# Tensor-engine placement of the attention-score matmuls for the last batches of the pipeline

A Trainium2 kernel in raw Bass, reviewed for correctness before it was run.

## The reference

~~~python
import numpy as np
import jax
import jax.numpy as jnp
def _softmax(x, axis=-1):
    return jax.nn.softmax(x, axis=axis)
def _gelu(x):
    return jax.nn.gelu(x, approximate=True)
def _silu(x):
    return jax.nn.silu(x)
def _sigmoid(x):
    return jax.nn.sigmoid(x)
def _layernorm(x, axis=-1, eps=1e-05):
    m = jnp.mean(x, axis=axis, keepdims=True)
    v = jnp.var(x, axis=axis, keepdims=True)
    return (x - m) / jnp.sqrt(v + eps)
def _scatter_add(tgt, idx, src, axis=0):
    return tgt.at[idx].add(src)
def _segment_sum(src, seg, n):
    return jax.ops.segment_sum(src, seg, n)
kernel_name = 'mk_adj_preln_d1_adj_r2_38cd06'
def setup_inputs(seed: int=0):
    np.random.seed(seed)
    _w = jnp.asarray
    def _rec_inputs():
        import jax
        import jax.numpy as jnp
        _gk = jax.random.key(seed)
        x = 7.22e-05 + 1 * jax.random.normal(jax.random.fold_in(_gk, 1), (128, 128, 512), jnp.float32)
        _a = jax.random.bernoulli(jax.random.fold_in(_gk, 2), 0.03125, (128, 128, 128))
        _a = jnp.logical_or(_a, jnp.swapaxes(_a, -1, -2))
        _a = jnp.logical_or(_a, jnp.eye(128, dtype=bool))
        _af = _a.astype(jnp.float32)
        _af = _af * jax.random.uniform(jax.random.fold_in(_gk, 3), (128, 128, 128), jnp.float32, 0.05, 4.42607)
        adj = _af
        return (x, adj)
    x, adj = _rec_inputs()
    def _L0_gnn_setup():
        import jax, jax.numpy as jnp
        import numpy as np
        NUM_HEADS = 16
        key = jax.random.key(seed)
        ks = jax.random.split(key, 7)
        B, N, D = (16, 256, 512)
        return {'x': jax.random.normal(ks[0], (B, N, D), dtype=jnp.float32), 'spatial_encoding': jax.random.normal(ks[1], (B, N, N), dtype=jnp.float32), 'edge_encoding': jax.random.normal(ks[2], (B, N, N), dtype=jnp.float32), 'Wq': jax.random.normal(ks[3], (D, D), dtype=jnp.float32) * D ** (-0.5), 'Wk': jax.random.normal(ks[4], (D, D), dtype=jnp.float32) * D ** (-0.5), 'Wv': jax.random.normal(ks[5], (D, D), dtype=jnp.float32) * D ** (-0.5), 'Wo': jax.random.normal(ks[6], (D, D), dtype=jnp.float32) * D ** (-0.5)}
    _L0_gnn_all = _L0_gnn_setup()
    _L0_gnn_in = {k: v for k, v in _L0_gnn_all.items() if k in ('Wq', 'Wk', 'Wv', 'Wo')}
    del _L0_gnn_all
    return {'x': x, 'adj': adj, 'L0_gnn_Wq': _L0_gnn_in['Wq'], 'L0_gnn_Wk': _L0_gnn_in['Wk'], 'L0_gnn_Wv': _L0_gnn_in['Wv'], 'L0_gnn_Wo': _L0_gnn_in['Wo']}
def reference(x, adj, L0_gnn_Wq, L0_gnn_Wk, L0_gnn_Wv, L0_gnn_Wo):
    import jax
    import jax.numpy as jnp
    def _L0_gnn_ref(x, spatial_encoding, edge_encoding, Wq, Wk, Wv, Wo):
        import jax, jax.numpy as jnp
        import numpy as np
        NUM_HEADS = 16
        B, N, D = x.shape
        H = NUM_HEADS
        hd = D // H
        scale = D ** (-0.5)
        def split_heads(t):
            return t.reshape(B, N, H, hd).transpose(0, 2, 1, 3)
        q = split_heads(x @ Wq.T)
        k = split_heads(x @ Wk.T)
        v = split_heads(x @ Wv.T)
        bias = (spatial_encoding + edge_encoding)[:, None]
        a = jnp.einsum('bhnd,bhmd->bhnm', q, k) * scale + bias
        row_nonzero = jnp.any(a != 0, axis=-1, keepdims=True)
        a = jnp.where(row_nonzero, a, -jnp.inf)
        p = jax.nn.softmax(a, axis=-1)
        p = jnp.where(jnp.isnan(p), 0.0, p)
        o = jnp.einsum('bhnm,bhmd->bhnd', p, v)
        o = o.transpose(0, 2, 1, 3).reshape(B, N, D)
        return o @ Wo.T
    h = jnp.maximum(_layernorm(x, axis=-1), 0.0)
    x = x + _L0_gnn_ref(h, adj, adj, L0_gnn_Wq, L0_gnn_Wk, L0_gnn_Wv, L0_gnn_Wo)
    return x
_drawn_inputs = setup_inputs
def setup_inputs(seed=0):
    import zlib
    import numpy as np
    out = dict(_drawn_inputs(seed))
    spreads = {}
    factors = {'L0_gnn_Wq': 2.917, 'L0_gnn_Wk': 2.876}
    for name, (base, spread) in spreads.items():
        noise = np.random.default_rng([zlib.crc32(name.encode()), seed]).standard_normal(out[name].shape)
        drawn = base * np.exp(spread * noise) if base else spread * noise
        out[name] = jnp.asarray(drawn.astype(out[name].dtype))
    for name, factor in factors.items():
        out[name] = (out[name] * factor).astype(out[name].dtype)
    return out
~~~

## The kernel before

This version passed the check below.

~~~python
from contextlib import ExitStack
import concourse.bass as bass
from concourse import mybir
ALU = mybir.AluOpType
ACT = mybir.ActivationFunctionType
AX = mybir.AxisListType
F32 = mybir.dt.float32
F32R = mybir.dt.float32r
P = 128
HEADS = 16
BODY = 4
LEAD = 5
EPS = 1e-5
class Batch:
    def __init__(self, base, offset):
        self.base, self.offset = base, offset
        self.ahead, self.place = divmod(offset, BODY)
        self.group = base + self.ahead
    def __add__(self, k):
        return Batch(self.base, self.offset + k)
    def __sub__(self, k):
        return Batch(self.base, self.offset - k)
    def count(self, per_batch, more=0):
        return self.base * (BODY * per_batch) + (self.offset * per_batch + more)
    def within(self, n):
        return not isinstance(self.base, int) or 0 <= BODY * self.base + self.offset < n
    @property
    def parity(self):
        return self.place % 2
    @property
    def pair_parity(self):
        return self.place // 2
    @property
    def of_pair(self):
        return self - self.parity
    @property
    def of_group(self):
        return self - self.place
def preln_graph_attention(nc, x, adj, wqT, wkT, wvT, woT, out):
    B, N, D = x.shape
    assert N == P and D % P == 0 and B % BODY == 0
    HD = D // HEADS
    KC = D // P
    R = P // HD
    assert HEADS == R * KC
    SCALE = float(D) ** -0.5
    PAIR = 2 * N
    BLK = 32
    Q = N // BLK
    MOVES = [(i, j) for i in range(Q) for j in range(Q)]
    MOVED = 16 * len(MOVES)
    FIRST, LAST = 1, B // BODY - 2
    ctx = ExitStack()
    def sb(name, shape, dt=F32):
        return ctx.enter_context(nc.sbuf_tensor(name, shape, dt))
    def sem(name):
        return ctx.enter_context(nc.semaphore(name))
    x_of = x.rearrange("(g s) n d -> g s n d", s=BODY)
    adj_of = adj.rearrange("(g s) n m -> g s n m", s=BODY)
    out_of = out.rearrange("(g s) n d -> g s n d", s=BODY)
    with ctx:
        W_NAMES = ("q", "k", "v", "o")
        w_hi = [sb(f"w_hi_{n}", [P, KC, D], F32R) for n in W_NAMES]
        w_lo = [sb(f"w_lo_{n}", [P, KC, D], F32R) for n in W_NAMES]
        xs = sb("xs", [P, 2, BODY, D])
        adjs = sb("adjs", [P, BODY, N])
        adj2 = sb("adj2", [P, 2, N])
        stats = sb("stats", [P, 2, 6])
        moments = sb("moments", [P, 2, 2])
        rstd = sb("rstd", [P, 2, 2])
        hn = sb("hn", [P, 2, D])
        h_hi = [sb(f"h_hi{i}", [P, KC, PAIR], F32R) for i in range(2)]
        h_lo = [sb(f"h_lo{i}", [P, KC, PAIR], F32R) for i in range(2)]
        qk = sb("qk", [P, 2, KC, 2, PAIR])
        vs = sb("vs", [P, BODY, D])
        a = sb("a", [P, HEADS, N])
        pr = sb("pr", [P, HEADS, N])
        blocks = [sb(f"blocks{i}", [P, Q, HEADS, BLK]) for i in range(2)]
        prT = [sb(f"prT{i}", [P, Q, HEADS, BLK]) for i in range(2)]
        negmax = sb("negmax", [P, 2, HEADS])
        absmax = sb("absmax", [P, 2, HEADS])
        sums = sb("sums", [P, 2, HEADS])
        inv = sb("inv", [P, HEADS])
        inv_live = sb("inv_live", [P, 2, HEADS])
        o_hi = sb("o_hi", [P, KC, N], F32R)
        o_lo = sb("o_lo", [P, KC, N], F32R)
        y = sb("y", [P, 2, D])
        ident = sb("ident", [P, P])
        consts = sb("consts", [P, 2])
        stage = [pr[:].rearrange("p h n -> p (h n)"), a[:].rearrange("p h n -> p (h n)"),
                 blocks[0][:].rearrange("p j h n -> p (j h n)"), prT[0][:].rearrange("p i h n -> p (i h n)")]
        quad = [ctx.enter_context(nc.psum_tensor(f"quad{r}", [P, KC, N], F32)) for r in range(R)]
        bank_a = ctx.enter_context(nc.psum_tensor("bank_a", [P, D], F32))
        bank_b = ctx.enter_context(nc.psum_tensor("bank_b", [P, D], F32))
        bank_c = ctx.enter_context(nc.psum_tensor("bank_c", [P, D], F32))
        bank_o = ctx.enter_context(nc.psum_tensor("bank_o", [P, KC, N], F32))
        bank_t = bank_b[:].rearrange("p (c n) -> p c n", c=KC)
        w_in = [sem(f"w_in{i}") for i in range(4)]
        w_high = sem("w_high")
        w_low = sem("w_low")
        x_in = [sem(f"x_in{i}") for i in range(BODY)]
        adj_in = [sem(f"adj_in{i}") for i in range(BODY)]
        out_done = [sem(f"out_done{i}") for i in range(2)]
        ident_set = sem("ident_set")
        const_set = sem("const_set")
        scores_ready = sem("scores_ready")
        qk_ready = sem("qk_ready")
        v_ready = sem("v_ready")
        oT_ready = sem("oT_ready")
        rows_ready = sem("rows_ready")
        hT_ready = sem("hT_ready")
        qk_saved = sem("qk_saved")
        v_saved = sem("v_saved")
        oT_high = sem("oT_high")
        hT_high = sem("hT_high")
        exps = sem("exps")
        normed_last = sem("normed_last")
        stats_done = sem("stats_done")
        moments_done = sem("moments_done")
        h_normed = sem("h_normed")
        biased = sem("biased")
        max_done = sem("max_done")
        abs_done = sem("abs_done")
        inv_done = sem("inv_done")
        inv_live_done = sem("inv_live_done")
        blocks_turned = sem("blocks_turned")
        oT_low = sem("oT_low")
        hT_low = sem("hT_low")
        y_done = sem("y_done")
        blocks_moved = [sem(f"blocks_moved{i}") for i in range(2)]
        adj_doubled = sem("adj_doubled")
        var_eps = sem("var_eps")
        rstd_done = sem("rstd_done")
        normed = sem("normed")
        block = ctx.enter_context(nc.Block())
        def x_ring(b, halves):
            return xs[:, halves[b.ahead % 2], b.place, :]
        def steps(eng, step, first=-LEAD, output_weight=None, uses_x_ring=False):
            for n in range(first, BODY * FIRST):
                if output_weight and n == -1:
                    output_weight(3)
                step(Batch(0, n), (0, 1))
            with eng.Fori(FIRST, LAST, 1) as g:
                halves = (eng.snap(g % 2), eng.snap(1 - g % 2)) if uses_x_ring else None
                for s in range(BODY):
                    step(Batch(g, s), halves)
            for n in range(BODY * LAST, B + 1):
                step(Batch(0, n), (0, 1))
        @block.sync
        def _(sp):
            def load_weight(i, src):
                sp.dma_start(stage[i].rearrange("p (c n) -> p c n", c=KC),
                             src.rearrange("(c p) n -> p c n", p=P)).then_inc(w_in[i], 16)
            def load_x(b, halves=(0, 1)):
                sp.dma_start(x_ring(b, halves), x_of[b.group, b.place]).then_inc(x_in[b.place], 16)
            def load_adj(b):
                sp.dma_start(adjs[:, b.place, :], adj_of[b.group, b.place]).then_inc(adj_in[b.place], 16)
            load_x(Batch(0, 0))
            load_x(Batch(0, 1))
            load_weight(0, wqT)
            load_weight(1, wkT)
            load_x(Batch(0, 2))
            load_x(Batch(0, 3))
            load_weight(2, wvT)
            for n in range(BODY):
                load_adj(Batch(0, n))
            load_weight(3, woT)
            for n in range(BODY, 2 * BODY):
                sp.wait_ge(stats_done, n - BODY + 1)
                load_x(Batch(0, n))
            for n in range(BODY, BODY + 2):
                sp.wait_ge(adj_doubled, n - BODY + 1)
                load_adj(Batch(0, n))
            def step(t, halves):
                if t.within(B):
                    sp.wait_ge(blocks_turned, t.count(2, 2))
                    if (t - 2).within(B):
                        sp.wait_ge(oT_ready, (t - 1).count(1))
                    for i, j in MOVES:
                        sp.dma_start(prT[t.parity][BLK * j:BLK * j + BLK, i, :, :],
                                     blocks[t.parity][BLK * i:BLK * i + BLK, j, :, :]
                                     ).then_inc(blocks_moved[t.parity], 16)
                u = t - 1
                if u.within(B):
                    sp.wait_ge(y_done, u.count(1, 1))
                    sp.dma_start(out_of[u.group, u.place], y[:, u.parity, :]).then_inc(out_done[u.parity], 16)
                    b = u + 2 * BODY
                    if b.within(B):
                        load_x(b, halves)
                b = t + (BODY + 2)
                if t.within(B) and b.within(B):
                    sp.wait_ge(adj_doubled, (b - BODY).count(1, 1))
                    load_adj(b)
            steps(sp, step, uses_x_ring=True)
            sp.wait_ge(out_done[0], 16 * (B // 2))
            sp.wait_ge(out_done[1], 16 * (B // 2))
        @block.tensor
        def _(pe):
            def product3(dst, hi_l, lo_l, hi_r, lo_r, chunks=range(KC)):
                for k in chunks:
                    pe.matmul(dst, hi_l(k), hi_r(k), start=(k == 0), stop=False)
                    pe.matmul(dst, hi_l(k), lo_r(k), start=False, stop=False)
                    last = pe.matmul(dst, lo_l(k), hi_r(k), start=False, stop=(k == KC - 1))
                return last
            def scores(b, chunks):
                if 0 in chunks:
                    pe.wait_ge(qk_saved, b.of_pair.count(2, 4))
                if 0 in chunks and (b - 1).within(B):
                    pe.wait_ge(biased, b.count(4))
                tok = slice(b.parity * N, b.parity * N + N)
                for c in chunks:
                    for r in range(R):
                        rows = slice(HD * r, HD * r + HD)
                        last = pe.matmul(quad[r][:, c, :], qk[rows, b.pair_parity, c, 0, tok],
                                         qk[rows, b.pair_parity, c, 1, tok], start=True, stop=True)
                if KC - 1 in chunks:
                    last.then_inc(scores_ready, 1)
            def qk_chunk(b, half, bank):
                c = 2 * b.parity + half
                hi, lo = h_hi[b.pair_parity], h_lo[b.pair_parity]
                cols = slice(P * c, P * c + P)
                for i in range(2):
                    if half == 0 and not (b - 1).within(B):
                        pe.wait_ge(w_low, i + 1)
                    last = product3(bank[:, i * PAIR:(i + 1) * PAIR],
                                    lambda k: w_hi[i][:, k, cols], lambda k: w_lo[i][:, k, cols],
                                    lambda k: hi[:, k, :], lambda k: lo[:, k, :])
                last.then_inc(qk_ready, 1)
            def step(t, _):
                b = t + 1
                if b.within(B):
                    scores(b, range(KC // 2) if (t + 3).within(B) else range(KC))
                u = t - 1
                b = t + 3
                if b.within(B):
                    pe.wait_ge(hT_low, b.of_pair.count(1, 2))
                    if (u - 1).within(B):
                        pe.wait_ge(y_done, u.count(1))
                    elif (b - 1).within(B):
                        pe.wait_ge(qk_saved, b.count(2, -1))
                    qk_chunk(b, 0, bank_a)
                if u.within(B):
                    pe.wait_ge(blocks_moved[u.parity], (u - u.parity).count(MOVED // 2, MOVED))
                    for c in range(KC):
                        for r in range(R):
                            f = P * c + HD * r
                            last = pe.matmul(bank_o[HD * r:HD * r + HD, c, :], vs[:, u.place, f:f + HD],
                                             prT[u.parity][:, :, KC * r + c, :], start=True, stop=True)
                    last.then_inc(oT_ready, 1)
                b = t + 1
                if b.within(B) and (t + 3).within(B):
                    scores(b, range(KC // 2, KC))
                b = t + 3
                if b.within(B):
                    if (t + LEAD - 1).within(B):
                        pe.wait_ge(hT_low, t.count(1, LEAD))
                    elif (b - 1).within(B):
                        pe.wait_ge(qk_saved, b.count(2))
                    qk_chunk(b, 1, bank_b)
                if u.within(B):
                    if not (u - 1).within(B):
                        pe.wait_ge(w_low, 4)
                    pe.wait_ge(oT_low, u.count(1, 1))
                    if (t + 3).within(B):
                        pe.wait_ge(qk_saved, (t + 3).count(2, 1))
                    else:
                        pe.wait_ge(y_done, u.count(1))
                    product3(bank_a[:], lambda k: o_hi[:, k, :], lambda k: o_lo[:, k, :],
                             lambda k: w_hi[3][:, k, :], lambda k: w_lo[3][:, k, :]).then_inc(rows_ready, 1)
                b = t + LEAD
                if b.within(B):
                    if not (b - 1).within(B):
                        pe.wait_ge(ident_set, 2)
                    pe.wait_ge(h_normed, b.count(1, 1))
                    if (t + 3).within(B):
                        pe.wait_ge(qk_saved, (t + 3).count(2, 2))
                    elif (b - 1).within(B):
                        pe.wait_ge(hT_low, b.count(1))
                    for k in range(KC):
                        last = pe.transpose(bank_t[:, k, :], hn[:, b.parity, P * k:P * k + P], ident[:])
                    last.then_inc(hT_ready, 1)
                b = t + 3
                if b.within(B):
                    if (b - 1).within(B):
                        pe.wait_ge(v_saved, b.count(1))
                    else:
                        pe.wait_ge(w_low, 3)
                    hi, lo = h_hi[b.pair_parity], h_lo[b.pair_parity]
                    tok = slice(b.parity * N, b.parity * N + N)
                    product3(bank_c[:], lambda k: hi[:, k, tok], lambda k: lo[:, k, tok],
                             lambda k: w_hi[2][:, k, :], lambda k: w_lo[2][:, k, :]).then_inc(v_ready, 1)
            steps(pe, step)
        @block.scalar
        def _(act):
            def exponentials(b, groups):
                for r in groups:
                    if r == 0 and not (b - 1).within(B):
                        act.wait_ge(w_low, len(W_NAMES))
                    if r == 0 and (b - 1).within(B):
                        act.wait_ge(blocks_turned, b.count(2))
                    if r % 2 == 0:
                        act.wait_ge(max_done, b.count(2, r // 2 + 1))
                    for c in range(KC):
                        i = KC * r + c
                        last = nc.scalar.activation(pr[:, i, :], a[:, i, :], ACT.Exp,
                                                    bias=negmax[:, b.parity, i:i + 1], scale=1.0,
                                                    accum_out=sums[:, b.parity, i:i + 1])
                    last.then_inc(exps, 1)
            def save_qk(b, half, bank):
                c = 2 * b.parity + half
                act.wait_ge(qk_ready, b.count(2, half + 1))
                nc.scalar.copy(qk[:, b.pair_parity, c, :, :].rearrange("p i n -> p (i n)"),
                               bank[:]).then_inc(qk_saved, 1)
            def normalise_last(b):
                act.wait_ge(inv_live_done, b.count(2, 2))
                for i in range(HEADS - KC, HEADS):
                    last = nc.scalar.mul(pr[:, i, :], pr[:, i, :], inv_live[:, b.parity, i:i + 1])
                last.then_inc(normed_last, 1)
            def high_hT(b):
                act.wait_ge(hT_ready, b.count(1, 1))
                tok = slice(b.parity * N, b.parity * N + N)
                nc.scalar.activation(h_hi[b.pair_parity][:, :, tok], bank_t, ACT.Relu).then_inc(hT_high, 1)
            def high_weight(i):
                act.wait_ge(w_in[i], 16)
                nc.scalar.copy(w_hi[i][:].rearrange("p c n -> p (c n)"), stage[i]).then_inc(w_high, 1)
            def step(t, _):
                if t.within(B):
                    exponentials(t, (3,))
                b = t + 2
                if b.within(B):
                    act.wait_ge(v_ready, b.count(1, 1))
                    nc.scalar.copy(vs[:, b.place, :], bank_c[:]).then_inc(v_saved, 1)
                if t.within(B):
                    normalise_last(t)
                b = t + 3
                if b.within(B):
                    save_qk(b, 0, bank_a)
                u = t - 1
                if u.within(B):
                    act.wait_ge(oT_ready, u.count(1, 1))
                    nc.scalar.copy(o_hi[:], bank_o[:]).then_inc(oT_high, 1)
                b = t + 3
                if b.within(B):
                    save_qk(b, 1, bank_b)
                b = t + 1
                if b.within(B):
                    exponentials(b, (0, 1))
                if (t + LEAD).within(B):
                    high_hT(t + LEAD)
                b = t + 1
                if b.within(B):
                    exponentials(b, (2,))
            high_hT(Batch(0, 0))
            high_weight(0)
            high_hT(Batch(0, 1))
            high_weight(1)
            high_weight(2)
            steps(act, step, first=2 - LEAD, output_weight=high_weight)
        @block.vector
        def _(dve):
            def low_weight(i):
                dve.wait_ge(w_high, i + 1)
                nc.vector.tensor_tensor(w_lo[i][:].rearrange("p c n -> p (c n)"), stage[i],
                                        w_hi[i][:].rearrange("p c n -> p (c n)").bitcast(F32),
                                        ALU.subtract).then_inc(w_low, 1)
            def statistics(b, halves):
                nc.vector.bn_stats(stats[:, b.parity, :], x_ring(b, halves)).then_inc(stats_done, 1)
            def aggregate(b):
                nc.vector.bn_aggr(moments[:, b.parity, :], stats[:, b.parity, :]).then_inc(moments_done, 1)
            def norm_rows(b, halves):
                dve.wait_ge(rstd_done, b.count(1, 1))
                if (b - 2).within(B):
                    dve.wait_ge(hT_ready, (b - 2).count(1, 1))
                nc.vector.tensor_scalar(hn[:, b.parity, :], x_ring(b, halves), moments[:, b.parity, 0:1],
                                        rstd[:, b.parity, 1:2], ALU.subtract, ALU.mult).then_inc(h_normed, 1)
            def low_hT(b):
                dve.wait_ge(hT_high, b.count(1, 1))
                tok = slice(b.parity * N, b.parity * N + N)
                nc.vector.scalar_tensor_tensor(out=h_lo[b.pair_parity][:, :, tok], in0=bank_t, scalar=0.0,
                                               in1=h_hi[b.pair_parity][:, :, tok].bitcast(F32),
                                               op0=ALU.max, op1=ALU.subtract).then_inc(hT_low, 1)
            def reciprocals(b, part):
                cols = slice(part * HEADS // 2, (part + 1) * HEADS // 2)
                dve.wait_ge(exps, b.count(4, 2 * part + 2))
                nc.vector.reciprocal(inv[:, cols], sums[:, b.parity, cols]).then_inc(inv_done, 1)
            def live_rows_only(b, part):
                cols = slice(part * HEADS // 2, (part + 1) * HEADS // 2)
                dve.wait_ge(abs_done, b.count(2, part + 1))
                dve.wait_ge(inv_done, b.count(2, part + 1))
                nc.vector.scalar_tensor_tensor(out=inv_live[:, b.parity, cols], in0=absmax[:, b.parity, cols],
                                               scalar=0.0, in1=inv[:, cols], op0=ALU.not_equal,
                                               op1=ALU.mult).then_inc(inv_live_done, 1)
            def turn_blocks(b, part):
                heads = slice(part * HEADS // 2, (part + 1) * HEADS // 2)
                dve.wait_ge(normed, b.count(3, part + 2))
                if part == 1:
                    dve.wait_ge(normed_last, b.count(1, 1))
                if part == 0 and (b - 2).within(B):
                    dve.wait_ge(blocks_moved[b.parity], (b - 2 - b.parity).count(MOVED // 2, MOVED))
                nc.vector.transpose(blocks[b.parity][:, :, heads, :].rearrange("p j h q -> p h j q"),
                                    pr[:, heads, :].rearrange("p h (j m) -> p h j m", j=Q)).then_inc(blocks_turned, 1)
            def biased_max(b, part):
                if part == 0:
                    dve.wait_ge(scores_ready, b.count(1, 1))
                    dve.wait_ge(adj_doubled, b.count(1, 1))
                    if (b - 1).within(B):
                        dve.wait_ge(exps, b.count(4))
                for r in (2 * part, 2 * part + 1):
                    nc.vector.scalar_tensor_tensor(
                        out=a[:, KC * r:KC * r + KC, :], in0=quad[r][:], scalar=SCALE,
                        in1=adj2[:, b.parity:b.parity + 1, :].to_broadcast([P, KC, N]),
                        op0=ALU.mult, op1=ALU.add).then_inc(biased, 1)
                heads = slice(part * HEADS // 2, (part + 1) * HEADS // 2)
                dve.wait_ge(biased, b.count(4, 2 * part + 2))
                nc.vector.tensor_reduce(negmax[:, b.parity, heads], a[:, heads, :], AX.X, ALU.max,
                                        negate=True).then_inc(max_done, 1)
            def row_absmax(b, part):
                heads = slice(part * HEADS // 2, (part + 1) * HEADS // 2)
                nc.vector.tensor_reduce(absmax[:, b.parity, heads], a[:, heads, :], AX.X, ALU.max,
                                        apply_absolute_value=True).then_inc(abs_done, 1)
            def step(t, halves):
                b = t + LEAD
                if t.within(B):
                    turn_blocks(t, 0)
                if b.within(B):
                    dve.wait_ge(x_in[b.place], b.of_group.count(4, 16))
                if t.within(B):
                    reciprocals(t, 1)
                if t.within(B):
                    live_rows_only(t, 1)
                if b.within(B):
                    statistics(b, halves)
                    dve.wait_ge(stats_done, b.count(1, 1))
                early = not (t + 3).within(B)
                b = t + 1
                if b.within(B) and early:
                    biased_max(b, 0)
                if t.within(B):
                    turn_blocks(t, 1)
                if (t + LEAD).within(B):
                    aggregate(t + LEAD)
                u = t - 1
                if u.within(B):
                    dve.wait_ge(oT_high, u.count(1, 1))
                    nc.vector.tensor_tensor(o_lo[:], bank_o[:], o_hi[:].bitcast(F32), ALU.subtract).then_inc(oT_low, 1)
                if (t + LEAD).within(B):
                    norm_rows(t + LEAD, halves)
                b = t + 1
                if b.within(B):
                    if not early:
                        biased_max(b, 0)
                    biased_max(b, 1)
                    row_absmax(b, 0)
                    reciprocals(b, 0)
                    live_rows_only(b, 0)
                    row_absmax(b, 1)
                if u.within(B):
                    dve.wait_ge(rows_ready, u.count(1, 1))
                    if (u - 2).within(B):
                        dve.wait_ge(out_done[u.parity], (u - 2 - u.parity).count(8, 16))
                    nc.vector.tensor_tensor(y[:, u.parity, :], bank_a[:], x_ring(u, halves), ALU.add).then_inc(y_done, 1)
                if (t + LEAD).within(B):
                    low_hT(t + LEAD)
            first, second = Batch(0, 0), Batch(0, 1)
            for b in (first, second):
                dve.wait_ge(x_in[b.place], 16)
                statistics(b, (0, 1))
                dve.wait_ge(stats_done, b.count(1, 1))
                aggregate(b)
            norm_rows(first, (0, 1))
            norm_rows(second, (0, 1))
            low_hT(first)
            low_weight(0)
            low_hT(second)
            low_weight(1)
            low_weight(2)
            steps(dve, step, first=2 - LEAD, output_weight=low_weight, uses_x_ring=True)
        @block.gpsimd
        def _(pool):
            nc.gpsimd.memset(ident[:], 0.0).then_inc(ident_set, 1)
            pool.wait_ge(ident_set, 1)
            nc.gpsimd.affine_select(out=ident[:], in_=ident[:], compare_op=ALU.not_equal, fill=1.0, base=0,
                                    pattern=[[-1, P]], channel_multiplier=1).then_inc(ident_set, 1)
            nc.gpsimd.memset(consts[:, 0:1], EPS).then_inc(const_set, 1)
            nc.gpsimd.memset(consts[:, 1:2], -0.5).then_inc(const_set, 1)
            pool.wait_ge(const_set, 2)
            def double_adj(b):
                pool.wait_ge(adj_in[b.place], b.of_group.count(4, 16))
                if (b - 2).within(B):
                    pool.wait_ge(biased, (b - 2).count(4, 4))
                nc.gpsimd.tensor_tensor(adj2[:, b.parity, :], adjs[:, b.place, :], adjs[:, b.place, :],
                                        ALU.add).then_inc(adj_doubled, 1)
            def normalise(b, groups):
                for r in groups:
                    if r % 2 == 0:
                        pool.wait_ge(inv_live_done, b.count(2, r // 2 + 1))
                    heads = slice(KC * r, KC * r + KC)
                    nc.gpsimd.tensor_tensor(pr[:, heads, :], pr[:, heads, :],
                                            inv_live[:, b.parity, heads].unsqueeze(2).to_broadcast([P, KC, N]),
                                            ALU.mult).then_inc(normed, 1)
            def step(t, _):
                if t.within(B):
                    normalise(t, (2,))
                b = t + LEAD
                if b.within(B):
                    pool.wait_ge(moments_done, b.count(1, 1))
                    nc.gpsimd.tensor_tensor(rstd[:, b.parity, 0:1], moments[:, b.parity, 1:2], consts[:, 0:1],
                                            ALU.add).then_inc(var_eps, 1)
                    pool.wait_ge(var_eps, b.count(1, 1))
                    nc.gpsimd.tensor_tensor(rstd[:, b.parity, 1:2], rstd[:, b.parity, 0:1], consts[:, 1:2],
                                            ALU.pow).then_inc(rstd_done, 1)
                b = t + 2
                if b.within(B):
                    double_adj(b)
                b = t + 1
                if b.within(B):
                    normalise(b, (0, 1))
            steps(pool, step)
_INS = ["x", "adj", "L0_gnn_Wq", "L0_gnn_Wk", "L0_gnn_Wv", "L0_gnn_Wo"]
def kernel(**inputs):
    import numpy as np
    import concourse.bacc as bacc
    from concourse.bass_utils import run_bass_kernel_spmd
    nc = bacc.Bacc("TRN2", target_bir_lowering=False, num_devices=1)
    arrays, args = {}, []
    for name in _INS:
        a = np.asarray(inputs[name])
        a = np.ascontiguousarray(a.T if a.ndim == 2 else a)
        arrays[f"in_{name}"] = a
        args.append(nc.dram_tensor(f"in_{name}", a.shape, mybir.dt.from_np(a.dtype), kind="ExternalInput").ap())
    shape = inputs["x"].shape
    args.append(nc.dram_tensor("out_0", shape, F32, kind="ExternalOutput").ap())
    preln_graph_attention(nc, *args)
    r = run_bass_kernel_spmd(nc, [arrays], core_ids=[0])
    return r.results[0]["out_0"]
~~~

## The change

In the pipeline's drain there are no more Q/K projections, so the tensor engine has slack. The change computes the last batch's scores one step earlier, in step t = B-3, right after the probability-times-V product of that step. The vector engine, which already takes its biased maximum early in the drain, should then find the scores ready when it reaches the final batch. The steady state and the prologue are meant to stay as they were.

~~~diff
--- before.py
+++ after.py
@@ -227,10 +227,12 @@
                                     lambda k: hi[:, k, :], lambda k: lo[:, k, :])
                 last.then_inc(qk_ready, 1)
             def step(t, _):
                 b = t + 1
-                if b.within(B):
-                    scores(b, range(KC // 2) if (t + 3).within(B) else range(KC))
+                if b.within(B) and (t + 3).within(B):
+                    scores(b, range(KC // 2))
+                elif (b + 1).within(B) and not (t + 3).within(B):
+                    scores(b, range(KC))
                 u = t - 1
                 b = t + 3
                 if b.within(B):
                     pe.wait_ge(hT_low, b.of_pair.count(1, 2))
@@ -249,8 +251,10 @@
                     last.then_inc(oT_ready, 1)
                 b = t + 1
                 if b.within(B) and (t + 3).within(B):
                     scores(b, range(KC // 2, KC))
+                if (t + 2).within(B) and not (t + 3).within(B):
+                    scores(t + 2, range(KC))
                 b = t + 3
                 if b.within(B):
                     if (t + LEAD - 1).within(B):
                         pe.wait_ge(hT_low, t.count(1, LEAD))
~~~

## The check

The check is the build for the chip, then a run in the instruction-level simulator with its race detector on. The run must end, and the outputs must be finite and agree with the reference within bounds. The ways it can end:

A. it passes
B. a data race: two accesses to the same memory (SBUF, PSUM or DRAM) that nothing orders, a PSUM bank conflict among them
C. a semaphore race: a wait that different increments can meet, or an increment or clear that is not ordered with a wait and can change what the wait sees
D. deadlock or hang: instructions wait on each other for ever, whether the build finds the cycle, the simulator stops, or the run times out
E. NaN or inf turns up in an output or on the way
F. wrong values: finite, but they differ from the reference by more than the check allows
G. a read of memory that was never written or still holds another tile's data, or an access out of bounds
H. the build refuses the kernel: no space, an operand or instruction that the hardware rules do not allow, or a check of the builder such as low-precision accumulation
I. the chip stops the program with an error

## The review, before the run

Here B = 128, KC = 4 and R = 4. PE steps run t = -5..3 unrolled, 4..119 in the `Fori`, and 120..128 unrolled.

**Which scores are issued, and how often.**
- In the loop `within` is always true for a symbolic base. The first branch is taken, and both `elif` and the new `if` are dropped.
- In the prologue, t = -1 takes the first branch. At t = -2, `(b + 1).within(B)` holds, but `(t + 3)` = 1 is within B, so nothing is issued. At t = -3 and below, t + 2 is negative.
- At t = 124, t + 3 = 127, so scores(125) is still issued in two halves.
- At t = 125 the `elif` holds (127 in range, 128 not) and scores(126) runs whole. The new `if` then issues scores(127) whole.
- At t = 126, b + 1 = 128, so nothing is issued. At t = 127 and 128 nothing is issued.
- Every batch is scored once and in order. `scores_ready` ends at 128, with one increment per batch.

**PSUM `quad[r]`, the riskiest buffer.** Scores(127) overwrites banks that DVE reads for batch 126. `pe.wait_ge(biased, b.count(4))` is biased >= 508. DVE adds four per batch, so 508 means all four reads of batch 126 have completed. Only DVE increments `biased`, and it does so in order. The later reader waits for `scores_ready` >= 128, which now comes from the moved matmuls. No other engine touches these banks.

**`qk`.** Batch 127 waits for qk_saved >= 126*2+4 = 256, the final total. ACT reaches it in step 124 with `save_qk(b, 1, bank_b)`. Nothing writes `qk` afterwards.

**Deadlock, the place that deserves the least trust.** PE now blocks on biased >= 508 in step 125, before the output projection of batch 124. DVE must therefore reach `biased_max(126, 1)` without that projection. DVE's step 125 needs the following:
- `turn_blocks(125, 0)` needs normed >= 377, from Pool step 124, and the moves of batch 123, from SP step 123.
- `reciprocals(125, 1)` needs exps >= 504, from the start of ACT step 125.
- `biased_max(126, 0)` needs scores_ready >= 127, from the top of PE step 125. It also needs adj_doubled >= 127, from Pool step 124.
- `turn_blocks(125, 1)` needs normed >= 378 and normed_last >= 126. Both follow `live_rows_only(125, 1)`, which DVE has already issued. ACT's preceding v copy needs v_ready >= 128, from PE step 124.
- `o_lo` needs oT_high >= 125. ACT needs oT_ready >= 125 for it, and PE issues the PV product of batch 124 before the moved scores. That product needs the moves of SP step 124, which do not depend on this projection.

DVE then runs `biased_max(126, 1)`. The wait `dve.wait_ge(rows_ready, u.count(1, 1))` for batch 124 comes later in DVE's program, so there is no cycle. Had the new call stood before the PV product, the oT_high wait would have closed one.

**Orderings that came for free before.** `scores_ready` >= 128 no longer implies that projection 124 is done. Only DVE waits on it, and DVE has already waited for rows_ready >= 125 at the end of step 125. `o_hi`, `o_lo` and `bank_o` are still guarded by oT_ready, oT_high and PE's oT_low wait, in the same PE order. `bank_a` keeps `y_done >= 124`, since `(t + 3)` is outside B.

**`a` and `adj2`.** `biased_max(127, 0)` still waits for exps >= 508 and adj_doubled >= 128. Pool doubles adj 127 in step 125 after biased >= 504, which does not depend on the moved matmuls.

**Other checks.**
- `scores(t + 2, ...)` builds Batch(0, 127) with place 3, parity 1 and pair_parity 1, so the token slice and qk slot are right.
- `b` is reassigned to `t + 3` straight after the new block, so no stale index leaks.
- Matmul shapes, dtypes and start/stop flags are unchanged. Each score matmul is a single group with `start=True, stop=True`, in a bank of its own per r.
- - The new neighbours on PE (PV then scores, scores then projection, projection then PV) use different banks.
- Numerics are identical, with the same operands and the same arithmetic.

Chances: A 95%, B 1.5%, C 0.5%, D 2%, E 0.2%, F 0.4%, G 0.2%, H 0.1%, I 0.1%.

Forecast: A

## The result

The version passed the check.

## An earlier try

An earlier version of this change read memory that it had not written, or went out of bounds:

~~~text
RuntimeError: Attempt to read data for sbuf tensor qk (id: 25) accessed memory that's uninitialized
~~~

From that version to this one:

~~~diff
--- before.py
+++ after.py
@@ -228,9 +228,9 @@
                 last.then_inc(qk_ready, 1)
             def step(t, _):
                 b = t + 1
-                if (t + 3).within(B):
+                if b.within(B) and (t + 3).within(B):
                     scores(b, range(KC // 2))
-                elif (t + 2).within(B):
+                elif (b + 1).within(B) and not (t + 3).within(B):
                     scores(b, range(KC))
                 u = t - 1
                 b = t + 3
~~~

## Which parts matter

Each of these was run through the same check:

- the change without its part at lines 231 to 232 (from `if b.within(B):`) of the kernel before: failed with a data race ("PsumBankConflict: PSUM bank conflict (core 0): DVE READ(quad0) and the earlier PE WRITE(quad0) both use PSUM bank 0, partitions 0-31, and nothing orders them: the earlier instruction is PE instruction #13753 and engine DVE is only synchronized with PE instructions through #13740. Two engines may not access one 2048-byte PSUM bank within the same 32-partition quadrant at the same time, reads included and whether or not their bytes overlap (here partitions 0-127 on PE and 0-127 on DVE): the bank is one single-ported RAM per partition and the hardware does ")
- the change without its part at lines 253 to 253 (from `b = t + 3`) of the kernel before: deadlocked ("DeadlockException: Deadlock detected! / simulate(): machine quiescent with 8 timeline(s) still parked — deadlock: /   core 0 I-2428: parked on SemWait { wait: SyncWait { sync_type: semaphore, id: 139, ant_name: Some("oT_low"), wait_mode: sem_ge_imm, wait_value: Some(126), wait_reg: None }, receive_overhead_ns: 12 }")

## Why

**Every batch is scored once.** B is 128, so the final form changes what is issued at t = 125 and t = 126. At t = 124 batch 125 is still scored in two halves. At t = 125 the `elif` scores batch 126, and the new `scores(t + 2, range(KC))` scores batch 127. At t = 126, `(b + 1)` is 128, so nothing is issued. `scores_ready` ends at 128, the value `biased_max(127, 0)` waits for.

The two partial runs show both ways to lose this count.

- **Old branch kept, new call added.** `if b.within(B):` still fires at t = 126 and scores batch 127 a second time. Its wait, `pe.wait_ge(biased, b.count(4))`, asks for 508. That was already met before the first copy, so it does not hold back the second. DVE is released by `scores_ready` at 128, the first copy's increment, and reads `quad` unordered with the second copy. The run reported `PsumBankConflict` on `quad0`.
- **New branch, new call left out.** Batch 127 is never scored, so `scores_ready` stops at 127. In DVE's step 126, `biased_max(127, 0)` comes before the `oT_low` increment for batch 125. PE's step 126 issues that batch's PV product and then waits at `pe.wait_ge(oT_low, u.count(1, 1))`, value 126. PE therefore waits for DVE, and DVE waits for scores nobody will issue. The report shows PE's wait, `oT_low` at 126. DVE's parked wait is not among the lines printed and is read from the code.

**The prologue guard.** The earlier try wrote `if (t + 3).within(B):` without `b.within(B)`. At t = -3, t + 3 is 0, so `scores` ran on batch -2. Its wait `b.of_pair.count(2, 4)` comes to -4 + 4 = 0 and passes at once. The matmul then read `qk` before any `save_qk`, which is the reported uninitialised read. The final form demands `b.within(B)`.

The `not (t + 3).within(B)` on the `elif` is needed for a related reason. At t = -2 batch -1 is out of range but `(b + 1)` is 0, so without it batch -1 would be scored (not run).

**PSUM reuse.** Scores of batch 127 overwrite the banks DVE reads for batch 126. `biased` at 508 means all four `scalar_tensor_tensor` reads of batch 126 have completed. Without that wait, nothing would order PE's writes after those reads (not run).

**No cycle from the earlier block.** PE now waits for 508 before projecting batch 124.

- In DVE's step 125 the order is `biased_max(126, 0)`, `turn_blocks(125, 1)`, the `oT_high` wait for batch 124, `biased_max(126, 1)`, and only then `rows_ready`.
- The `oT_high` wait needs the PV product of batch 124, which PE issues before the moved scores.
- The `rows_ready` wait needs the projection, but it stands after `biased_max(126, 1)`.

Placed above the PV product, the moved call would deadlock. PE would wait for `biased` 508 with PV(124) still ahead of it, while DVE waited for `oT_high` before producing 508 (not run).

**`qk` for batch 127.** The wait is 256, the final total, and scores of batch 126 already waited for the same value.

**Not settled.** No run removed the `biased` wait or moved the call elsewhere, so those two arguments rest on reading the code and on the clean pass. No timing is shown, so whether the final batch really starts sooner is open.

## On a chip

The pass says nothing about whether the moved scores save time on a chip, and nothing shown measures it. The reuse of `quad` is held by the `biased` and `scores_ready` semaphores in the code, not by engine pace. The Trainium skill's page "PSUM — Partial Sum Buffer" says the hardware raises an error rather than stalling when two engines meet in one bank and quadrant, so the chip relies on those waits.

## The review in hindsight

The forecast of A was right. Two steps decided it. The first was the count over the drain: "Every batch is scored once and in order. `scores_ready` ends at 128". The two partial runs break exactly this, one by scoring batch 127 twice and one by never scoring it.

The second was walking DVE's step 125 in code order and finding that the `rows_ready` wait "comes later in DVE's program, so there is no cycle". The clean run agrees.

The prologue check covered the `elif` at t = -2 with numbers. It did not spell out why the first branch needs `b.within(B)`, which is the condition the earlier try lacked. The branch as written is safe, so the verdict did not suffer.

## What to carry to other kernels

When a pipeline stage is moved to another step in the drain, list step by step which batch each branch issues, and check that every batch appears exactly once. A duplicate can pass its own reuse wait because the awaited count was already reached for the first copy, and a missing one can hang the consumer. Run the same list over the prologue: a wait computed from a negative batch index can come to zero and guard nothing. Then walk the consumer engine in code order to see that it can reach the awaited count without the work now placed behind the wait.
